# Prologue of the MLP pass: order of the first loads, the first high/low splits and the output-projection weight split

A Trainium2 kernel in raw Bass, reviewed for correctness before it was run.

## The reference

~~~python
import numpy as np
import jax
import jax.numpy as jnp
def _softmax(x, axis=-1):
    return jax.nn.softmax(x, axis=axis)
def _gelu(x):
    return jax.nn.gelu(x, approximate=True)
def _silu(x):
    return jax.nn.silu(x)
def _sigmoid(x):
    return jax.nn.sigmoid(x)
def _layernorm(x, axis=-1, eps=1e-05):
    m = jnp.mean(x, axis=axis, keepdims=True)
    v = jnp.var(x, axis=axis, keepdims=True)
    return (x - m) / jnp.sqrt(v + eps)
def _scatter_add(tgt, idx, src, axis=0):
    return tgt.at[idx].add(src)
def _segment_sum(src, seg, n):
    return jax.ops.segment_sum(src, seg, n)
kernel_name = 'mk_flamingo_gated_d1_seqx_r2_800faf'
def setup_inputs(seed: int=0):
    np.random.seed(seed)
    _w = jnp.asarray
    def _rec_inputs():
        import jax
        import jax.numpy as jnp
        _rk = jax.random.key(seed)
        x = 7.22e-05 + 1 * jax.random.normal(jax.random.fold_in(_rk, 1), (8, 512, 512), jnp.float32)
        _lenS = 512 - jax.random.randint(jax.random.fold_in(_rk, 7), (8,), 0, max(1, 512 // 4) + 1, jnp.int32)
        _lenS2 = 512 - jax.random.randint(jax.random.fold_in(_rk, 8), (8,), 0, max(1, 512 // 4) + 1, jnp.int32)
        _ctx_1024P = jax.random.normal(jax.random.fold_in(_rk, 11), (8, 16, 512), jnp.float32)
        _ctx_1024c = jax.random.dirichlet(jax.random.fold_in(_rk, 511), 0.3 * jnp.ones((16,), jnp.float32), (8, 512))
        _ctx_1024t = jnp.einsum('bsk,bkd->bsd', _ctx_1024c, _ctx_1024P)
        _ctx_1024t = _ctx_1024t * jax.lax.rsqrt(jnp.mean(jnp.square(_ctx_1024t)) + 1e-12) * 0.953939
        ctx_1024 = 4.13588e-05 + 0.999923 * (_ctx_1024t + 0.3 * jax.random.normal(jax.random.fold_in(_rk, 611), (8, 512, 512), jnp.float32))
        _g = jax.random.normal(jax.random.fold_in(_rk, 9001), (2, 1), jnp.float32)
        _g = jnp.sign(_g) * jnp.maximum(jnp.abs(_g), 1.0) + (_g == 0) * 1.0
        g_xattn = _g[0]
        g_ffn = _g[1]
        return (x, ctx_1024, g_xattn, g_ffn)
    x, ctx_1024, g_xattn, g_ffn = _rec_inputs()
    def _L0_xattn_setup():
        import jax, jax.numpy as jnp
        import numpy as np
        B, S, D, H, DK = (4, 1024, 512, 16, 64)
        def _proj(x, W, b):
            y = jnp.einsum('bsd,ed->bse', x, W) + b
            return y.reshape(x.shape[0], x.shape[1], H, DK).transpose(0, 2, 1, 3)
        key = jax.random.key(seed)
        ks = jax.random.split(key, 10)
        scale = 1.0 / np.sqrt(D)
        return {'input_Q': jax.random.normal(ks[0], (B, S, D), jnp.float32), 'input_K': jax.random.normal(ks[1], (B, S, D), jnp.float32), 'input_V': jax.random.normal(ks[2], (B, S, D), jnp.float32), 'Wq': jax.random.normal(ks[3], (H * DK, D), jnp.float32) * scale, 'bq': jax.random.normal(ks[4], (H * DK,), jnp.float32) * scale, 'Wk': jax.random.normal(ks[5], (H * DK, D), jnp.float32) * scale, 'bk': jax.random.normal(ks[6], (H * DK,), jnp.float32) * scale, 'Wv': jax.random.normal(ks[7], (H * DK, D), jnp.float32) * scale, 'bv': jax.random.normal(ks[8], (H * DK,), jnp.float32) * scale, 'Wo': jax.random.normal(ks[9], (D, H * DK), jnp.float32) * scale}
    _L0_xattn_all = _L0_xattn_setup()
    _L0_xattn_in = {k: v for k, v in _L0_xattn_all.items() if k in ('Wq', 'bq', 'Wk', 'bk', 'Wv', 'bv', 'Wo')}
    del _L0_xattn_all
    def _L0_ffn_setup():
        import jax, jax.numpy as jnp
        import numpy as np
        B, S, D_MODEL, D_HIDDEN = (4, 1024, 512, 2048)
        def act_quant(x):
            scale = 127.0 / jnp.clip(jnp.max(jnp.abs(x), axis=-1, keepdims=True), 1e-05)
            return jnp.clip(jnp.round(x * scale), -128, 127) / scale
        def weight_quant(w):
            scale = 1.0 / jnp.clip(jnp.mean(jnp.abs(w)), 1e-05)
            return jnp.clip(jnp.round(w * scale), -1, 1) / scale
        def bit_linear(x, w):
            xq = x + jax.lax.stop_gradient(act_quant(x) - x)
            wq = w + jax.lax.stop_gradient(weight_quant(w) - w)
            return jnp.einsum('bsd,hd->bsh', xq, wq)
        def depthwise_conv1d(x_bcl, w, b):
            y = jax.lax.conv_general_dilated(x_bcl, w, window_strides=(1,), padding=[(1, 1)], dimension_numbers=('NCH', 'OIH', 'NCH'), feature_group_count=x_bcl.shape[1])
            return y + b[None, :, None]
        key = jax.random.key(seed)
        ks = jax.random.split(key, 5)
        lim1 = 1.0 / np.sqrt(D_MODEL)
        lim2 = 1.0 / np.sqrt(D_HIDDEN)
        limc = 1.0 / np.sqrt(3.0)
        return {'x': jax.random.normal(ks[0], (B, S, D_MODEL), dtype=jnp.float32), 'w1': jax.random.uniform(ks[1], (D_HIDDEN, D_MODEL), jnp.float32, -lim1, lim1), 'conv_w': jax.random.uniform(ks[2], (D_HIDDEN, 1, 3), jnp.float32, -limc, limc), 'conv_b': jax.random.uniform(ks[3], (D_HIDDEN,), jnp.float32, -limc, limc), 'w2': jax.random.uniform(ks[4], (D_MODEL, D_HIDDEN), jnp.float32, -lim2, lim2)}
    _L0_ffn_all = _L0_ffn_setup()
    _L0_ffn_in = {k: v for k, v in _L0_ffn_all.items() if k in ('w1', 'conv_w', 'conv_b', 'w2')}
    del _L0_ffn_all
    return {'x': x, 'ctx_1024': ctx_1024, 'g_xattn': g_xattn, 'g_ffn': g_ffn, 'L0_xattn_Wq': _L0_xattn_in['Wq'], 'L0_xattn_bq': _L0_xattn_in['bq'], 'L0_xattn_Wk': _L0_xattn_in['Wk'], 'L0_xattn_bk': _L0_xattn_in['bk'], 'L0_xattn_Wv': _L0_xattn_in['Wv'], 'L0_xattn_bv': _L0_xattn_in['bv'], 'L0_xattn_Wo': _L0_xattn_in['Wo'], 'L0_ffn_w1': _L0_ffn_in['w1'], 'L0_ffn_conv_w': _L0_ffn_in['conv_w'], 'L0_ffn_conv_b': _L0_ffn_in['conv_b'], 'L0_ffn_w2': _L0_ffn_in['w2']}
def reference(x, ctx_1024, g_xattn, g_ffn, L0_xattn_Wq, L0_xattn_bq, L0_xattn_Wk, L0_xattn_bk, L0_xattn_Wv, L0_xattn_bv, L0_xattn_Wo, L0_ffn_w1, L0_ffn_conv_w, L0_ffn_conv_b, L0_ffn_w2):
    import jax
    import jax.numpy as jnp
    def _L0_xattn_ref(input_Q, input_K, input_V, Wq, bq, Wk, bk, Wv, bv, Wo):
        import jax, jax.numpy as jnp
        import numpy as np
        B, S, D, H, DK = (4, 1024, 512, 16, 64)
        def _proj(x, W, b):
            y = jnp.einsum('bsd,ed->bse', x, W) + b
            return y.reshape(x.shape[0], x.shape[1], H, DK).transpose(0, 2, 1, 3)
        Q = _proj(input_Q, Wq, bq)
        K = _proj(input_K, Wk, bk)
        V = _proj(input_V, Wv, bv)
        scores = jnp.einsum('bhqd,bhkd->bhqk', Q, K) / np.sqrt(DK).astype(np.float32)
        attn = jax.nn.softmax(scores, axis=-1)
        context = jnp.einsum('bhqk,bhkd->bhqd', attn, V)
        context = context.transpose(0, 2, 1, 3).reshape(input_Q.shape[0], -1, H * DK)
        return jnp.einsum('bse,de->bsd', context, Wo)
    def _L0_ffn_ref(x, w1, conv_w, conv_b, w2):
        import jax, jax.numpy as jnp
        import numpy as np
        B, S, D_MODEL, D_HIDDEN = (4, 1024, 512, 2048)
        def act_quant(x):
            scale = 127.0 / jnp.clip(jnp.max(jnp.abs(x), axis=-1, keepdims=True), 1e-05)
            return jnp.clip(jnp.round(x * scale), -128, 127) / scale
        def weight_quant(w):
            scale = 1.0 / jnp.clip(jnp.mean(jnp.abs(w)), 1e-05)
            return jnp.clip(jnp.round(w * scale), -1, 1) / scale
        def bit_linear(x, w):
            xq = x + jax.lax.stop_gradient(act_quant(x) - x)
            wq = w + jax.lax.stop_gradient(weight_quant(w) - w)
            return jnp.einsum('bsd,hd->bsh', xq, wq)
        def depthwise_conv1d(x_bcl, w, b):
            y = jax.lax.conv_general_dilated(x_bcl, w, window_strides=(1,), padding=[(1, 1)], dimension_numbers=('NCH', 'OIH', 'NCH'), feature_group_count=x_bcl.shape[1])
            return y + b[None, :, None]
        h = bit_linear(x, w1)
        h = depthwise_conv1d(h.transpose(0, 2, 1), conv_w, conv_b)
        h = h.transpose(0, 2, 1)
        h = jax.nn.silu(h)
        return bit_linear(h, w2)
    x = x + jnp.tanh(g_xattn[0]) * _L0_xattn_ref(_layernorm(x, axis=-1), ctx_1024, ctx_1024, L0_xattn_Wq, L0_xattn_bq, L0_xattn_Wk, L0_xattn_bk, L0_xattn_Wv, L0_xattn_bv, L0_xattn_Wo)
    x = x + jnp.tanh(g_ffn[0]) * _L0_ffn_ref(_layernorm(x, axis=-1), L0_ffn_w1, L0_ffn_conv_w, L0_ffn_conv_b, L0_ffn_w2)
    return x
_drawn_inputs = setup_inputs
def setup_inputs(seed=0):
    import zlib
    import numpy as np
    out = dict(_drawn_inputs(seed))
    spreads = {}
    factors = {'L0_xattn_bq': 6.805, 'L0_xattn_bk': 8.0}
    for name, (base, spread) in spreads.items():
        noise = np.random.default_rng([zlib.crc32(name.encode()), seed]).standard_normal(out[name].shape)
        drawn = base * np.exp(spread * noise) if base else spread * noise
        out[name] = jnp.asarray(drawn.astype(out[name].dtype))
    for name, factor in factors.items():
        out[name] = (out[name] * factor).astype(out[name].dtype)
    return out
~~~

## The kernel before

This version passed the check below.

Parts that the change does not touch are left out, as marked.

~~~python
from contextlib import ExitStack
import concourse.bass as bass
from concourse import mybir
P = 128
ALU = mybir.AluOpType
ACT = mybir.ActivationFunctionType
F32 = mybir.dt.float32
F32R = mybir.dt.float32r
BF16 = mybir.dt.bfloat16
AX_X = mybir.AxisListType.X
NB, S, D = 8, 512, 512
H, DK = 16, 64
HD = H * DK
F = 2048
DC = D // P
TC = S // P
NP = H // 2
FC = F // P
UP_AHEAD = 6
WP = 4
LN_EPS = 1e-5
QUANT_EPS = 1e-5
ROUND = 1.5 * 2.0**23
STAGES = 3
UNITS = 2 * H
TASKS = []
# ... lines 27 to 31 left out
SPLIT_CTX = {24: (0, 1), 25: (2,), 26: (3,)}
TASKS.sort(key=lambda t: t[:2])
FIRST_TASKS = [t for t in TASKS if t[4] == 1]
NFIRST, NTASKS = len(FIRST_TASKS), len(TASKS)
assert [t[2:4] for t in FIRST_TASKS] == [("X", 0), ("V", 0), ("X", 1), ("K", 0), ("X", 2), ("X", 3), ("Q", 0), ("V", 1)]
FIRST_AFTER = {3: (0,), 5: (1,), 7: (2,), 9: (3,), 10: (4,), 11: (5, 6, 7)}
# ... lines 38 to 54 left out
def attention_pass(nc, x, ctx_t, wq_t, wk_t, wv_t, bq, bk, bv, ident_dram, context_dram):
    with ExitStack() as stack:
        def sb(name, shape, dt):
            return stack.enter_context(nc.sbuf_tensor(name, shape, dt))
        def sem(name):
            return stack.enter_context(nc.semaphore(name))
        scores = stack.enter_context(nc.psum_tensor("scores", [P, 2, 2, S], F32))
        turned = stack.enter_context(nc.psum_tensor("turned", [P, 2, TC, P], F32))
        proj = stack.enter_context(nc.psum_tensor("proj", [P, S], F32))
        out_acc = stack.enter_context(nc.psum_tensor("out_acc", [P, S], F32))
# ... lines 65 to 141 left out
        def _(sp):
            sp.dma_start(x_sb[:], x[0].rearrange("(t p) d -> p t d", p=P)).then_inc(x_in, 16)
            sp.dma_start(ident[:], ident_dram).then_inc(consts_in, 16)
            sp.dma_start(bq_sb[:], bq).then_inc(consts_in, 16)
            sp.dma_start(bk_sb[:], bk).then_inc(consts_in, 16)
            sp.dma_start(bv_sb[:], bv).then_inc(consts_in, 16)
            for i, (w, c) in enumerate(order):
                wait(sp, weight_low, i + 1 - STAGES)
# ... lines 150 to 153 left out
            def copy_k(bt, count, pair, ahead):
# ... lines 155 to 157 left out
                sp.dma_start(kHH[0:64, a, 1].bitcast(F32), kHH[64:128, a, 1].bitcast(F32)).then_inc(k_copied[a], 16)
            copy_k(None, [t[2] for t in FIRST_TASKS].index("K") + 1, 0, 0)
            def body(bt):
                for u in range(UNITS):
# ... lines 162 to 187 left out
        def _(pool):
# ... lines 189 to 193 left out
            def context_low(base, c):
                pool.wait_ge(ct_high, base + c + 1)
                pool.tensor_tensor(ctL[:, c], ct_raw[:, c % 2], ctH[:, c].bitcast(F32), ALU.subtract).then_inc(ct_low, 1)
            def normalise(bt, u):
                for q in range(2):
# ... lines 199 to 215 left out
        def _(act):
            def copy_scaled(out, in_, scale):
                return act.activation(out, in_, ACT.Copy, scale=scale)
            def context_high(base, c, count):
                act.wait_ge(ct_in[c % 2], base * 8 + 16 * (c // 2 + 1))
                if count is not None:
                    act.wait_ge(task_done, count)
                act.copy(ctH[:, c], ct_raw[:, c % 2]).then_inc(ct_high, 1)
            def high_part(bt, count, kind, which, ahead):
                act.wait_ge(task_done, count)
                acc = bank(bt, count)
                if kind == "X":
                    dst = xnH[:, :, which * P:(which + 1) * P]
                    act.copy(dst, acc[:].rearrange("p (c q) -> p c q", c=DC)).then_inc(task_high, 1)
                elif kind == "V":
                    free_v(act, bt, which, ahead)
                    act.copy(v_part(which, 0), acc[:].rearrange("p (t h d) -> p t h d", t=2, h=4)).then_inc(task_high, 1)
                else:
                    free_pair(act, bt, which, ahead)
# ... lines 235 to 237 left out
                    act.activation(dst[64:128, a, 1], acc[64:128], ACT.Identity, bias=bias[64:128, which:which + 1]).then_inc(task_high, 1)
            act.wait_ge(consts_in, 64)
            act.mul(bq8[:], bq_sb[:], w_scale["q"]).then_inc(bias_scaled, 1)
            for c in (0, 1):
                context_high(0, c, None)
            for i, (w, c) in enumerate(order):
                act.wait_ge(stage_in[i % STAGES], 16 * (i // STAGES + 1))
                copy_scaled(weights[w][0][:, c], stage(i), w_scale[w]).then_inc(weight_high, 1)
                if i in (1, 2):
                    context_high(0, i + 1, None)
                if i == 4:
                    act.wait_ge(bias_scaled, 1)
                for n in FIRST_AFTER.get(i, ()):
                    high_part(None, n + 1, *FIRST_TASKS[n][2:4], 0)
            def exponentials(bt, u):
                act.wait_ge(max_done, bt.upto(UNITS, u + 1))
# ... lines 254 to 258 left out
            def turned_high(bt, u):
                for q in range(2):
                    act.wait_ge(turned_done, bt.upto(2 * UNITS, 2 * u + q + 1))
                    if u % 2 == 0 and q == 0:
                        wait(act, pv_done, bt.upto(H, u // 2))
                    act.copy(pt_tile(ptH, u, q), turned[:, q]).then_inc(pt_high, 1)
            def upper_rows(bt, h):
                act.wait_ge(pv_done, bt.upto(H, h + 1))
                wait(act, context_done, bt.upto(H, h))
                act.copy(low_rows[:], out_acc[64:128]).then_inc(low_rows_done, 1)
            exponentials(Batch(0), 0)
            def body(bt):
                for u in range(UNITS):
# ... lines 272 to 281 left out
                    if u in SPLIT_CTX and not bt.last:
                        last_reader = next(n for n, t in enumerate(TASKS) if t[2:] == ("K", NP - 1, 0))
                        for c in SPLIT_CTX[u]:
                            context_high(bt.b * DC + DC, c, task_count(bt, last_reader))
                if bt.last:
                    turned_high(bt, UNITS - 1)
# ... lines 288 to 290 left out
        def _(dve):
            def layer_norm_stats(n):
# ... lines 293 to 300 left out
                dve.wait_ge(mean_done, n + 1)
                dve.tensor_scalar(var_eps[:], mean_var[:, :, 1], LN_EPS, None, ALU.add).then_inc(var_done, 1)
            def layer_norm(n):
                dve.wait_ge(rstd_done, n + 1)
                for t in range(TC):
                    dve.tensor_scalar(x_sb[:, t], x_sb[:, t], mean_var[:, t, 0:1], rstd[:, t:t + 1],
                                      ALU.subtract, ALU.mult).then_inc(xn_done, 1)
            def low_part(bt, count, kind, which, ahead):
                dve.wait_ge(task_high, count)
                acc = bank(bt, count)
                if kind == "X":
                    cols = slice(which * P, (which + 1) * P)
                    dve.tensor_tensor(xnL[:, :, cols], acc[:].rearrange("p (c q) -> p c q", c=DC), xnH[:, :, cols].bitcast(F32),
                                      ALU.subtract).then_inc(task_low, 1)
                elif kind == "V":
                    for t in range(2):
                        src = acc[:, t * 4 * DK:(t + 1) * 4 * DK].rearrange("p (h d) -> p h d", h=4)
                        ins = dve.tensor_tensor(v_part(which, 1)[:, t], src, v_part(which, 0)[:, t].bitcast(F32), ALU.subtract)
                    ins.then_inc(task_low, 1)
                else:
# ... lines 321 to 324 left out
                    for head, rows in ((0, lo), (1, hi)):
                        ins = dve.scalar_tensor_tensor(dst[head], acc[rows], bias[rows, p], src[rows, a, head].bitcast(F32),
                                                       ALU.add, ALU.subtract)
                    ins.then_inc(task_low, 1)
            layer_norm_stats(0)
            for i, (w, c) in enumerate(order):
                dve.wait_ge(weight_high, i + 1)
                dve.scalar_tensor_tensor(weights[w][1][:, c], stage(i), w_scale[w],
                                         weights[w][0][:, c].bitcast(F32), ALU.mult, ALU.subtract).then_inc(weight_low, 1)
                if i == 0:
                    layer_norm(0)
                for n in FIRST_AFTER.get(i, ()):
                    low_part(None, n + 1, *FIRST_TASKS[n][2:4], 0)
            def row_max(bt, u):
                dve.wait_ge(scores_done, bt.upto(UNITS, u + 1))
# ... lines 340 to 345 left out
            def turned_low(bt, u):
                for q in range(2):
                    dve.wait_ge(pt_high, bt.upto(2 * UNITS, 2 * u + q + 1))
                    dve.tensor_tensor(pt_tile(ptL, u, q), turned[:, q], pt_tile(ptH, u, q).bitcast(F32), ALU.subtract).then_inc(pt_low, 1)
            def add_context(bt, h):
                dve.wait_ge(low_rows_done, bt.upto(H, h + 1))
# ... lines 352 to 381 left out
        def _(pe):
            def terms(high_low_a, high_low_b):
                (aH, aL), (bH, bL) = high_low_a, high_low_b
                return (aH, bH), (aL, bH), (aH, bL)
            def project(bt, count, kind, which, ahead, half=None):
                acc = bank(bt, count)
                if half != 1:
                    left = count - (2 if bt is None and kind != "Q" else 1)
                    wait(pe, task_high, left)
                    wait(pe, task_low, left)
                if kind == "X":
                    pe.wait_ge(xn_done, which + 1 if bt is None else bt.upto(TC, TC + which + 1))
                    for c in range(DC):
                        mm = pe.transpose(acc[:, c * P:(c + 1) * P], x_sb[:, which, c * P:(c + 1) * P], ident[:])
                elif kind == "V":
                    if ahead or bt is None:
                        pe.wait_ge(ct_low, DC if bt is None else bt.upto(DC, 2 * DC))
                    v = which // 2
                    for i in range(2):
# ... lines 401 to 408 left out
                else:
                    chunks = range(DC) if half is None else range(half * DC // 2, (half + 1) * DC // 2)
                    n = 3 * chunks[0]
                    for c in chunks:
# ... lines 413 to 415 left out
                if half != 0:
                    mm.then_inc(task_done, 1)
            pe.wait_ge(consts_in, 64)
            for n, t in enumerate(FIRST_TASKS):
                if t[2] in "VKQ":
                    pe.wait_ge(weight_low, arrived[t[2].lower()])
                project(None, n + 1, t[2], t[3], 0)
            def score(bt, u):
                h = u // 2
# ... lines 425 to 459 left out
            def body(bt):
                for u in range(UNITS):
# ... lines 462 to 473 left out
                    for n, kind, which, ahead in tasks_of(bt, u, 1):
                        project(bt, task_count(bt, n), kind, which, ahead, 1 if scores_first(u) else None)
                if bt.last:
                    turn(bt, UNITS - 1)
                    weigh(bt, H - 1)
            over_batches(pe, body)
def mlp_pass(nc, x, context_dram, wo_t, w1_t, w2_t, conv_w, conv_b, g_xattn, g_ffn, ident_dram, ident16_dram, out):
    with ExitStack() as stack:
        def sb(name, shape, dt):
            return stack.enter_context(nc.sbuf_tensor(name, shape, dt))
        def sem(name):
            return stack.enter_context(nc.semaphore(name))
        down_acc = stack.enter_context(nc.psum_tensor("down_acc", [P, TC, D], F32))
        wo_acc = stack.enter_context(nc.psum_tensor("wo_acc", [P, D], F32))
        up_acc = stack.enter_context(nc.psum_tensor("up_acc", [P, 2, S], F32))
        misc = stack.enter_context(nc.psum_tensor("misc", [P, S], F32))
        woH, woL = sb("woH", [P, NP, D], F32R), sb("woL", [P, NP, D], F32R)
        w1q, w2q = sb("w1q", [P, DC, F], BF16), sb("w2q", [P, FC, D], BF16)
        c_raw = sb("c_raw", [P, 2, S], F32)
        cH, cL = sb("cH", [P, NP, S], F32R), sb("cL", [P, NP, S], F32R)
# ... lines 494 to 505 left out
        taps, conv_bias = sb("taps", [P, FC, 3], F32), sb("conv_bias", [P, FC], F32)
        gates, tanh_gates = sb("gates", [P, 2], F32), sb("tanh_gates", [P, 2], F32)
        abs_sum, abs_total = sb("abs_sum", [P, 2, WP], F32), sb("abs_total", [P, 2], F32)
        w_mean, w_inv, down_gain = sb("w_mean", [P, 2], F32), sb("w_inv", [P, 2], F32), sb("down_gain", [P, 1], F32)
        stats, mean_var = sb("stats_m", [P, TC, 6], F32), sb("mean_var_m", [P, TC, 2], F32)
        var_eps, rstd, minus_half = sb("var_eps_m", [P, TC], F32), sb("rstd_m", [P, TC], F32), sb("minus_half_m", [P, TC], F32)
        up_max, up_step, up_inv, up_gain = (sb(n, [P, TC], F32) for n in ("up_max", "up_step", "up_inv", "up_gain"))
        down_max, down_step, down_inv, out_gain = (sb(n, [P, TC], F32) for n in ("down_max", "down_step", "down_inv", "out_gain"))
        consts_in, w_free = sem("consts_m"), sem("w_free")
        w_in = [sem(f"w_in{c}") for c in range(WP)]
        wo_in, wo_high, wo_low = sem("wo_in"), sem("wo_high"), sem("wo_low")
        w_summed, w_total, w_ready = sem("w_summed"), sem("w_total"), sem("w_ready")
        zeros_set, half_set, ones_set, gates_done = sem("zeros_set"), sem("half_set_m"), sem("ones_set"), sem("gates_done")
        c_in = [sem(f"c_in{i}") for i in range(2)]
        c_high, c_low = sem("c_high"), sem("c_low")
# ... lines 521 to 533 left out
        WO_AFTER = {UP_AHEAD + t + 1: t for t in range(1, TC)}
        ADD_AFTER = {UP_AHEAD + 1 + t: t for t in range(TC)}
        QUANTISE_AFTER = {UP_AHEAD + 2 + t: t for t in range(TC)}
        TURN_AFTER = {UP_AHEAD + 3 + t: t for t in range(TC)}
        SPLIT_AFTER = {11: (0, 1), 12: (2, 3), 13: (4, 5)}
        SPLIT_LAST = (6, 7)
        POOL_TAPS = (6, 7, 8, 9)
        right_tap = down_diag_sb[:].rearrange("p t k -> p (t k)")
        def conv_ready(n, f):
            if f in POOL_TAPS:
                return pool_conv_done, n * len(POOL_TAPS) + POOL_TAPS.index(f) + 1
            return conv_done, n * (FC - len(POOL_TAPS)) + sum(g not in POOL_TAPS for g in range(f + 1))
        OUT_AT = FC - TC
        stage = act_out[:].rearrange("p c s -> p (c s)")
        wo_stage = act_q[:].rearrange("p c s -> p (c s)").bitcast(F32).rearrange("p (c d) -> p c d", c=NP)
        block = stack.enter_context(nc.Block())
        def over_batches2(eng, body):
            body(Batch(0, first=True), 0)
            with eng.Fori(0, (NB - 4) // 2) as two:
                body(Batch(two * 2 + 1), 1)
                body(Batch(two * 2 + 2), 0)
            body(Batch(NB - 3), 1)
            body(Batch(NB - 2, two_ahead=False), 0)
            body(Batch(NB - 1, last=True, two_ahead=False), 1)
        @block.sync
        def _(sp):
            def load_context(n, c):
                wait(sp, c_low, n * NP + c - 1)
                sp.dma_start(c_raw[:, c % 2], context_dram[n * NP + c]).then_inc(c_in[c % 2], 16)
            def load_x(n, par, t):
                rows = x[n].rearrange("(t p) d -> t p d", p=P)
                sp.dma_start(x1[:, par, t], rows[t]).then_inc(x_in[t], 16)
            w1_stage = stage.rearrange("p (c f) -> p c f", c=DC)
            w2_stage = stage.rearrange("p (c d) -> p c d", c=FC)
            sp.dma_start(gates[:, 0:1], g_xattn).then_inc(consts_in, 16)
            sp.dma_start(gates[:, 1:2], g_ffn).then_inc(consts_in, 16)
            for c in range(WP):
                sp.dma_start(w1_stage[:, c], w1_t[c * P:(c + 1) * P, :]).then_inc(w_in[c], 16)
            sp.dma_start(ident[:], ident_dram).then_inc(consts_in, 16)
            sp.dma_start(ident16[:], ident16_dram).then_inc(consts_in, 16)
            sp.dma_start(taps[:], conv_w).then_inc(consts_in, 16)
            sp.dma_start(conv_bias[:], conv_b).then_inc(consts_in, 16)
            sp.dma_start(wo_stage, wo_t.rearrange("(c p) d -> p c d", p=P)).then_inc(wo_in, 16)
            for c in range(2):
                load_context(0, c)
            for t in range(TC):
                load_x(0, 0, t)
            for c in range(2, NP):
                load_context(0, c)
            sp.wait_ge(w_free, 1)
            for c in range(WP):
                n = FC // WP
                sp.dma_start(w2_stage[:, c * n:(c + 1) * n], w2_t[c * n * P:(c + 1) * n * P, :].rearrange("(c p) d -> p c d", p=P)).then_inc(w_in[c], 16)
            for t in range(TC):
                load_x(1, 1, t)
            for c in range(NP):
                load_context(1, c)
            def body(bt, par):
                if bt.two_ahead:
                    for c in range(NP):
                        load_context(bt.b + 2, c)
                for t in range(TC):
                    sp.wait_ge(out_done, bt.upto(TC, t + 1))
                    rows = out[bt.b].rearrange("(t p) d -> t p d", p=P)
                    sp.dma_start(rows[t], act_out[:, OUT_AT + t]).then_inc(stored[t], 16)
                    if bt.two_ahead:
                        load_x(bt.b + 2, par, t)
            over_batches2(sp, body)
            for t in range(TC):
                sp.wait_ge(stored[t], 16 * NB)
        @block.gpsimd
        def _(pool):
            pool.memset(minus_half[:], -0.5).then_inc(half_set, 1)
            pool.memset(ones[:], 1.0).then_inc(ones_set, 1)
            pool.memset(hidden[:], 0.0).then_inc(zeros_set, 1)
            pool.wait_ge(half_set, 1)
            def context_low(n, c):
                pool.wait_ge(c_high, n * NP + c + 1)
                pool.tensor_tensor(cL[:, c], c_raw[:, c % 2], cH[:, c].bitcast(F32), ALU.subtract).then_inc(c_low, 1)
            def inverse_deviation(n, t):
                pool.wait_ge(var_done, n * TC + t + 1)
                pool.tensor_tensor(rstd[:, t:t + 1], var_eps[:, t:t + 1], minus_half[:, t:t + 1], ALU.pow).then_inc(rstd_done, 1)
# ... lines 616 to 624 left out
                if f in POOL_TAPS:
                    pool.wait_ge(right_product_done, n * len(POOL_TAPS) + POOL_TAPS.index(f) + 1)
                    wait_apart(pool, left_added, n * FC + f + 1)
                    pool.tensor_tensor(conv[:, f % 2], conv[:, f % 2], right_tap, ALU.add).then_inc(pool_conv_done, 1)
            for f in range(UP_AHEAD):
                add_left_tap(0, f)
            def body(bt, par):
                for f in range(UP_AHEAD, FC):
                    add_left_tap(bt.b, f)
                    if f in SPLIT_AFTER and bt.two_ahead:
                        for c in SPLIT_AFTER[f]:
                            context_low(bt.b + 2, c)
                    if f in ADD_AFTER and not bt.last:
                        inverse_deviation(bt.b + 1, ADD_AFTER[f])
                if not bt.last:
                    add_left_tap(bt.b + 1, 0)
                    add_left_tap(bt.b + 1, 1)
                if bt.two_ahead:
                    for c in SPLIT_LAST:
                        context_low(bt.b + 2, c)
                pool.wait_ge(down_quant_done, bt.upto(1, 1))
                for f in range(1, FC, 2):
                    pool.tensor_tensor(act_out[:, f], act_out[:, f], down_quant[:], ALU.mult).then_inc(scaled_odd, 1)
                    if 1 < f // 2 + 1 < UP_AHEAD and not bt.last:
                        add_left_tap(bt.b + 1, f // 2 + 1)
            over_batches2(pool, body)
        @block.scalar
        def _(act):
            def magnitudes(i, c, junk):
                act.wait_ge(w_in[c], 16 * (i + 1))
                piece = slice(c * D * F // P // WP, (c + 1) * D * F // P // WP)
                junk = junk[:].rearrange("p c s -> p (c s)")
                act.activation(junk[:, piece], stage[:, piece], ACT.Abs, accum_out=abs_sum[:, i, c:c + 1]).then_inc(w_summed, 1)
            for c in range(WP):
                magnitudes(0, c, w1q)
            act.wait_ge(consts_in, 96)
            act.activation(tanh_gates[:], gates[:], ACT.Tanh).then_inc(gates_done, 1)
            act.wait_ge(wo_in, 16)
            act.copy(woH[:], wo_stage).then_inc(wo_high, 1)
            def context_high(n, c, count):
                act.wait_ge(c_in[c % 2], 64 * n + 16 * (c // 2 + 1))
                wait(act, wo_done, count)
                act.copy(cH[:, c], c_raw[:, c % 2]).then_inc(c_high, 1)
            def copy_xqT(n, par, t):
                act.wait_ge(xqT_turned, n * TC + t + 1)
                cols = misc[:].bitcast(BF16)[:, 0:D].rearrange("p (c q) -> p c q", c=DC)
                act.copy(xqT[:, par, :, t * P:(t + 1) * P], cols).then_inc(xqT_done, 1)
            def copy_up_scale(n):
                act.wait_ge(up_spread, n + 1)
                wait(act, hidden_done, n * FC)
                act.copy(up_scale[:], misc[:]).then_inc(up_scale_done, 1)
            for c in range(NP):
                context_high(0, c, 0)
            for t in range(TC):
                copy_xqT(0, 0, t)
                if t == 1:
                    for c in range(WP):
                        magnitudes(1, c, w2q)
            copy_up_scale(0)
            for c in range(NP):
                context_high(1, c, TC)
            def tap_products(n, f):
                act.wait_ge(hidden_done, n * FC + f + 1)
                act.activation(left_tap[:, f % 2], hidden[:, f % 4, 0:S], ACT.Copy, scale=taps[:, f, 0:1])
                wait(act, act_done, n * FC + f - 1)
                act.activation(conv[:, f % 2], hidden[:, f % 4, 1:S + 1], ACT.Identity, bias=conv_bias[:, f:f + 1],
                               scale=taps[:, f, 1:2]).then_inc(products_done, 1)
                if f in POOL_TAPS:
                    if f > POOL_TAPS[0]:
                        act.wait_ge(*conv_ready(n, f - 1))
                    act.activation(right_tap, hidden[:, f % 4, 2:S + 2], ACT.Copy, scale=taps[:, f, 2:3]).then_inc(right_product_done, 1)
            def silu(n, f, first=False):
                act.wait_ge(*conv_ready(n, f))
                if first:
                    if f == 0:
                        act.wait_ge(w_free, 2)
                elif f < UP_AHEAD:
                    act.wait_ge(act_q_done, n * FC - FC + f + 1)
                elif f == UP_AHEAD:
                    act.wait_ge(act_q_done, n * FC)
                if f >= OUT_AT:
                    wait(act, stored[f - OUT_AT], n * 16)
                act.activation(act_out[:, f], conv[:, f % 2], ACT.Silu).then_inc(act_done, 1)
            for f in range(UP_AHEAD):
                if f >= 2:
                    silu(0, f - 2, True)
                tap_products(0, f)
            def body(bt, par):
                for f in range(UP_AHEAD, FC):
                    silu(bt.b, f - 2, bt.first)
                    tap_products(bt.b, f)
                    if f in SPLIT_AFTER and bt.two_ahead:
                        for c in SPLIT_AFTER[f]:
                            context_high(bt.b + 2, c, bt.upto(TC, 2 * TC))
                    if f in TURN_AFTER and not bt.last:
                        copy_xqT(bt.b + 1, 1 - par, TURN_AFTER[f])
# ... lines 721 to 726 left out
                if bt.two_ahead:
                    for c in SPLIT_LAST:
                        context_high(bt.b + 2, c, bt.upto(TC, 2 * TC))
                if not bt.last:
                    tap_products(bt.b + 1, 1)
                act.wait_ge(down_spread, bt.upto(1, 1))
                wait(act, scaled_even, bt.upto(FC // 2, 0))
                wait(act, scaled_odd, bt.upto(FC // 2, 0))
                act.copy(down_quant[:], misc[:]).then_inc(down_quant_done, 1)
                if not bt.last:
                    for f in range(2, UP_AHEAD):
# ... lines 738 to 741 left out
        def _(dve):
            class Chain:
                def __init__(self, before):
                    self.before, self.n = before, 0
                def then(self, ins, apart=False):
                    self.n += 1
                    ins.then_inc(dve_step, 1)
                    (wait_apart if apart else wait)(dve, dve_step, self.before + self.n)
            def add_attention(chain, n, par, t):
                dve.wait_ge(wo_done, n * TC + t + 1)
                dve.wait_ge(x_in[t], (n + 1) * 16)
                dve.scalar_tensor_tensor(x1[:, par, t], wo_acc[:] if t == 0 else down_acc[:, t], tanh_gates[:, 0:1], x1[:, par, t], ALU.mult, ALU.add).then_inc(x1_done, 1)
                dve.wait_ge(x1_done, n * TC + t + 1)
                chain.then(dve.bn_stats(stats[:, t], x1[:, par, t]), apart=True)
                chain.then(dve.bn_aggr(mean_var[:, t], stats[:, t]))
                dve.tensor_scalar(var_eps[:, t:t + 1], mean_var[:, t, 1:2], LN_EPS, None, ALU.add).then_inc(var_done, 1)
            def quantise_tile(chain, n, par, t):
                dve.wait_ge(rstd_done, n * TC + t + 1)
                wait(dve, xq_done, n * TC + t)
                tile, col = xn[:], slice(t, t + 1)
                chain.then(dve.tensor_scalar(tile, x1[:, par, t], mean_var[:, t, 0:1], rstd[:, col], ALU.subtract, ALU.mult))
                chain.then(dve.tensor_reduce(up_max[:, col], tile, AX_X, ALU.max, apply_absolute_value=True))
                chain.then(dve.tensor_scalar(up_step[:, col], up_max[:, col], QUANT_EPS, 1 / 127, ALU.max, ALU.mult))
                chain.then(dve.reciprocal(up_inv[:, col], up_step[:, col]))
                dve.tensor_scalar(up_gain[:, col], up_step[:, col], w_mean[:, 0:1], None, ALU.mult)
                chain.then(dve.tensor_scalar(tile, tile, up_inv[:, col], ROUND, ALU.mult, ALU.add))
                wait(dve, xqT_turned, n * TC + t + 1 - TC)
                dve.tensor_scalar(xq[:, t], tile, ROUND, None, ALU.subtract).then_inc(xq_done, 1)
                if t == 0:
                    wait(dve, up_scale_done, n)
                ins = dve.tensor_scalar(up_diag_sb[:, t], ident[:], up_gain[:, col], None, ALU.mult)
                if t == TC - 1:
                    ins.then_inc(up_diag, 1)
            head = Chain(0)
            def quantise_weight(i, wq):
                dve.wait_ge(w_total, i + 1)
                head.then(dve.tensor_reduce(abs_total[:, i:i + 1], down_acc[:, 0, i * WP:(i + 1) * WP], AX_X, ALU.add))
                head.then(dve.tensor_scalar(w_mean[:, i:i + 1], abs_total[:, i:i + 1], 1.0 / (D * F), QUANT_EPS, ALU.mult, ALU.max))
                head.then(dve.reciprocal(w_inv[:, i:i + 1], w_mean[:, i:i + 1]))
                head.then(dve.tensor_scalar(stage, stage, w_inv[:, i:i + 1], ROUND, ALU.mult, ALU.add))
                wq = wq[:].rearrange("p c s -> p (c s)")
                dve.tensor_scalar(wq, stage, ROUND, 1.0, ALU.subtract, ALU.min).then_inc(w_free, 1)
                dve.wait_ge(w_free, i + 1)
                dve.tensor_scalar(wq, wq, -1.0, None, ALU.max).then_inc(w_ready, 1)
            quantise_weight(0, w1q)
            dve.wait_ge(consts_in, 96)
            dve.wait_ge(zeros_set, 1)
            dve.wait_ge(wo_high, 1)
            dve.tensor_tensor(woL[:], wo_stage, woH[:].bitcast(F32), ALU.subtract).then_inc(wo_low, 1)
            dve.wait_ge(gates_done, 1)
            for t in range(TC):
                add_attention(head, 0, 0, t)
                quantise_tile(head, 0, 0, t)
            quantise_weight(1, w2q)
            head.then(dve.tensor_scalar(down_gain[:], w_mean[:, 1:2], tanh_gates[:, 1:2], None, ALU.mult))
            HEAD = head.n
            OWN, AHEAD = 6, 7 * TC
            def scale_hidden(n, f):
                dve.wait_ge(up_done, n * FC + f + 1)
                if f == 0:
                    dve.wait_ge(up_scale_done, n + 1)
                if f >= 4:
                    wait(dve, *conv_ready(n, f - 4))
                else:
                    wait(dve, *conv_ready(n - 1, f - 4 + FC))
                dve.tensor_tensor(hidden[:, f % 4, 1:S + 1], up_acc[:, f % 2], up_scale[:], ALU.mult).then_inc(hidden_done, 1)
            def add_right_tap(n, f):
                if f in POOL_TAPS:
                    return
                dve.wait_ge(left_added, n * FC + f + 1)
                dve.scalar_tensor_tensor(conv[:, f % 2], hidden[:, f % 4, 2:S + 2], taps[:, f, 2:3], conv[:, f % 2],
                                         ALU.mult, ALU.add).then_inc(conv_done, 1)
            for f in range(UP_AHEAD):
                if f >= 2:
                    add_right_tap(0, f - 2)
                scale_hidden(0, f)
            def largest(dst, begin, end):
                return dve.tensor_reduce(dst, act_out[:, begin:end].rearrange("p f s -> p s f"), AX_X, ALU.max,
                                         apply_absolute_value=True)
            def body(bt, par):
                chain = Chain(bt.upto(OWN + AHEAD, HEAD))
                for f in range(UP_AHEAD, FC):
# ... lines 824 to 849 left out
                for t in range(TC):
                    ins = dve.tensor_scalar(down_diag_sb[:, t], ident[:], down_inv[:, t:t + 1], None, ALU.mult)
                ins.then_inc(down_diag, 1)
                dve.tensor_scalar(out_gain[:], down_step[:], down_gain[:], None, ALU.mult)
                if not bt.last:
                    add_right_tap(bt.b + 1, 0)
                    scale_hidden(bt.b + 1, 2)
                dve.wait_ge(down_quant_done, bt.upto(1, 1))
                for f in range(0, FC, 2):
# ... lines 859 to 862 left out
                    wait_apart(dve, scaled_even, bt.upto(FC // 2, f // 2 + 1))
                    dve.tensor_scalar(act_q[:, f], act_out[:, f], ROUND, ROUND, ALU.add, ALU.subtract).then_inc(act_q_done, 1)
                    wait_apart(dve, scaled_odd, bt.upto(FC // 2, f // 2 + 1))
                    dve.tensor_scalar(act_q[:, f + 1], act_out[:, f + 1], ROUND, ROUND, ALU.add, ALU.subtract).then_inc(act_q_done, 1)
                if not bt.last:
                    assert chain.n == OWN + AHEAD
# ... lines 869 to 874 left out
        def _(pe):
            def wo_tile(n, t):
# ... lines 877 to 883 left out
                for c in range(NP):
                    for a, b in ((cH, woH), (cL, woH), (cH, woL)):
                        mm = pe.matmul(acc, a[:, c, t * P:(t + 1) * P], b[:, c], start=(i == 0), stop=(i == 3 * NP - 1))
                        i += 1
# ... lines 888 to 902 left out
            def total_magnitude(i):
                pe.wait_ge(w_summed, (i + 1) * WP)
                pe.matmul(down_acc[:, 0, i * WP:(i + 1) * WP], ones[:], abs_sum[:, i], start=True, stop=True).then_inc(w_total, 1)
            pe.wait_ge(ones_set, 1)
            total_magnitude(0)
            pe.wait_ge(consts_in, 96)
            pe.wait_ge(wo_low, 1)
            for t in range(TC):
                wo_tile(0, t)
# ... lines 912 to 916 left out
            def up(n, par, f):
                wait(pe, hidden_done, n * FC + f - 1)
                for c in range(DC):
                    mm = pe.matmul(up_acc[:, f % 2], w1q[:, c, f * P:(f + 1) * P], xqT[:, par, c], start=(c == 0), stop=(c == DC - 1))
                mm.then_inc(up_done, 1)
            pe.wait_ge(w_ready, 1)
# ... lines 923 to 968 left out
def gated_cross_attention_block(nc, x, ctx_t, wq_t, wk_t, wv_t, bq, bk, bv, wo_t, w1_t, w2_t, conv_w, conv_b,
                                g_xattn, g_ffn, ident, ident16, out):
    context_dram = nc.dram_tensor("context_dram", [NB * NP, P, S], F32).ap()
    attention_pass(nc, x, ctx_t, wq_t, wk_t, wv_t, bq, bk, bv, ident, context_dram)
    mlp_pass(nc, x, context_dram, wo_t, w1_t, w2_t, conv_w, conv_b, g_xattn, g_ffn, ident, ident16, out)
def kernel(x, ctx_1024, g_xattn, g_ffn, L0_xattn_Wq, L0_xattn_bq, L0_xattn_Wk, L0_xattn_bk, L0_xattn_Wv, L0_xattn_bv,
           L0_xattn_Wo, L0_ffn_w1, L0_ffn_conv_w, L0_ffn_conv_b, L0_ffn_w2):
# ... lines 976 to 979 left out
    def turned(a, *axes):
        return np.ascontiguousarray(np.transpose(np.asarray(a), axes or None))
    arrays = {
        "x": np.ascontiguousarray(x),
# ... lines 984 to 986 left out
        "bv": turned(np.reshape(L0_xattn_bv, (H, DK))),
        "wo_t": turned(L0_xattn_Wo), "w1_t": turned(L0_ffn_w1), "w2_t": turned(L0_ffn_w2),
        "conv_w": turned(np.reshape(L0_ffn_conv_w, (FC, P, 3)), 1, 0, 2),
        "conv_b": turned(np.reshape(L0_ffn_conv_b, (FC, P))),
# ... lines 991 to 996 left out
    args = {name: nc.dram_tensor(f"in_{name}", a.shape, mybir.dt.from_np(a.dtype), kind="ExternalInput").ap()
            for name, a in arrays.items()}
    out = nc.dram_tensor("out_x", (NB, S, D), F32, kind="ExternalOutput").ap()
# ... lines 1000 to 1003 left out
~~~

## The change

The change shortens the start of the second pass by letting batch 0's context chunks arrive between the four pieces of `w1`. ScalarE then alternates between summing weight magnitudes and making the high parts of the context. The output-projection weight is loaded sooner. Its low part is computed inside the first weight quantisation, so that TensorE can begin its projection tiles before the quantised `w1` is finished.

~~~diff
--- before.py
+++ after.py
@@ -568,19 +568,21 @@
             sp.dma_start(gates[:, 0:1], g_xattn).then_inc(consts_in, 16)
             sp.dma_start(gates[:, 1:2], g_ffn).then_inc(consts_in, 16)
             for c in range(WP):
                 sp.dma_start(w1_stage[:, c], w1_t[c * P:(c + 1) * P, :]).then_inc(w_in[c], 16)
+                if c == 0:
+                    load_context(0, 0)
+                load_context(0, c + 1)
+            sp.dma_start(wo_stage, wo_t.rearrange("(c p) d -> p c d", p=P)).then_inc(wo_in, 16)
+            load_context(0, WP + 1)
             sp.dma_start(ident[:], ident_dram).then_inc(consts_in, 16)
             sp.dma_start(ident16[:], ident16_dram).then_inc(consts_in, 16)
             sp.dma_start(taps[:], conv_w).then_inc(consts_in, 16)
             sp.dma_start(conv_bias[:], conv_b).then_inc(consts_in, 16)
-            sp.dma_start(wo_stage, wo_t.rearrange("(c p) d -> p c d", p=P)).then_inc(wo_in, 16)
-            for c in range(2):
+            for c in range(WP + 2, NP):
                 load_context(0, c)
             for t in range(TC):
                 load_x(0, 0, t)
-            for c in range(2, NP):
-                load_context(0, c)
             sp.wait_ge(w_free, 1)
             for c in range(WP):
                 n = FC // WP
                 sp.dma_start(w2_stage[:, c * n:(c + 1) * n], w2_t[c * n * P:(c + 1) * n * P, :].rearrange("(c p) d -> p c d", p=P)).then_inc(w_in[c], 16)
@@ -654,14 +656,8 @@
                 act.wait_ge(w_in[c], 16 * (i + 1))
                 piece = slice(c * D * F // P // WP, (c + 1) * D * F // P // WP)
                 junk = junk[:].rearrange("p c s -> p (c s)")
                 act.activation(junk[:, piece], stage[:, piece], ACT.Abs, accum_out=abs_sum[:, i, c:c + 1]).then_inc(w_summed, 1)
-            for c in range(WP):
-                magnitudes(0, c, w1q)
-            act.wait_ge(consts_in, 96)
-            act.activation(tanh_gates[:], gates[:], ACT.Tanh).then_inc(gates_done, 1)
-            act.wait_ge(wo_in, 16)
-            act.copy(woH[:], wo_stage).then_inc(wo_high, 1)
             def context_high(n, c, count):
                 act.wait_ge(c_in[c % 2], 64 * n + 16 * (c // 2 + 1))
                 wait(act, wo_done, count)
                 act.copy(cH[:, c], c_raw[:, c % 2]).then_inc(c_high, 1)
@@ -672,9 +668,17 @@
             def copy_up_scale(n):
                 act.wait_ge(up_spread, n + 1)
                 wait(act, hidden_done, n * FC)
                 act.copy(up_scale[:], misc[:]).then_inc(up_scale_done, 1)
-            for c in range(NP):
+            for c in range(WP):
+                magnitudes(0, c, w1q)
+                context_high(0, c, 0)
+            context_high(0, WP, 0)
+            act.wait_ge(consts_in, 96)
+            act.activation(tanh_gates[:], gates[:], ACT.Tanh).then_inc(gates_done, 1)
+            act.wait_ge(wo_in, 16)
+            act.copy(woH[:], wo_stage).then_inc(wo_high, 1)
+            for c in range(WP + 1, NP):
                 context_high(0, c, 0)
             for t in range(TC):
                 copy_xqT(0, 0, t)
                 if t == 1:
@@ -772,23 +776,26 @@
                 ins = dve.tensor_scalar(up_diag_sb[:, t], ident[:], up_gain[:, col], None, ALU.mult)
                 if t == TC - 1:
                     ins.then_inc(up_diag, 1)
             head = Chain(0)
-            def quantise_weight(i, wq):
+            def quantise_weight(i, wq, between=None):
                 dve.wait_ge(w_total, i + 1)
                 head.then(dve.tensor_reduce(abs_total[:, i:i + 1], down_acc[:, 0, i * WP:(i + 1) * WP], AX_X, ALU.add))
                 head.then(dve.tensor_scalar(w_mean[:, i:i + 1], abs_total[:, i:i + 1], 1.0 / (D * F), QUANT_EPS, ALU.mult, ALU.max))
                 head.then(dve.reciprocal(w_inv[:, i:i + 1], w_mean[:, i:i + 1]))
                 head.then(dve.tensor_scalar(stage, stage, w_inv[:, i:i + 1], ROUND, ALU.mult, ALU.add))
+                if between:
+                    between()
                 wq = wq[:].rearrange("p c s -> p (c s)")
                 dve.tensor_scalar(wq, stage, ROUND, 1.0, ALU.subtract, ALU.min).then_inc(w_free, 1)
                 dve.wait_ge(w_free, i + 1)
                 dve.tensor_scalar(wq, wq, -1.0, None, ALU.max).then_inc(w_ready, 1)
-            quantise_weight(0, w1q)
+            def split_wo():
+                dve.wait_ge(wo_high, 1)
+                dve.tensor_tensor(woL[:], wo_stage, woH[:].bitcast(F32), ALU.subtract).then_inc(wo_low, 1)
+            quantise_weight(0, w1q, between=split_wo)
             dve.wait_ge(consts_in, 96)
             dve.wait_ge(zeros_set, 1)
-            dve.wait_ge(wo_high, 1)
-            dve.tensor_tensor(woL[:], wo_stage, woH[:].bitcast(F32), ALU.subtract).then_inc(wo_low, 1)
             dve.wait_ge(gates_done, 1)
             for t in range(TC):
                 add_attention(head, 0, 0, t)
                 quantise_tile(head, 0, 0, t)
~~~

## The check

The check is the build for the chip, then a run in the instruction-level simulator with its race detector on. The run must end, and the outputs must be finite and agree with the reference within bounds. The ways it can end:

A. it passes
B. a data race: two accesses to the same memory (SBUF, PSUM or DRAM) that nothing orders, a PSUM bank conflict among them
C. a semaphore race: a wait that different increments can meet, or an increment or clear that is not ordered with a wait and can change what the wait sees
D. deadlock or hang: instructions wait on each other for ever, whether the build finds the cycle, the simulator stops, or the run times out
E. NaN or inf turns up in an output or on the way
F. wrong values: finite, but they differ from the reference by more than the check allows
G. a read of memory that was never written or still holds another tile's data, or an access out of bounds
H. the build refuses the kernel: no space, an operand or instruction that the hardware rules do not allow, or a check of the builder such as low-precision accumulation
I. the chip stops the program with an error

## The review, before the run

The change only reorders three instruction streams, so the main risks are a wait cycle and an order that the old sequence gave for free.

**Wait cycle between sync, ScalarE and GpSimd.** This is the place that deserves the least trust. `load_context(0, c)` waits for `c_low >= c - 1`, and sync now reaches such waits while `w1` pieces are still unissued.
- Sync issues w1[0], ctx0 and ctx1 without waiting, then w1[1]. ctx2 needs `c_low` 1, so ScalarE must finish `magnitudes(0, 0)` and `context_high(0, 0)`. Both inputs are already issued.
- After w1[2], ctx3 needs `c_low` 2. That is ScalarE through ctx1, behind `magnitudes(0, 1)`; w1[1] is issued.
- After w1[3], ctx4 needs 3, which is ScalarE through ctx2, behind w1[2].
- After `wo_stage`, ctx5 needs 4, which is ScalarE through ctx3, behind w1[3].
- The last four constants follow. ScalarE's `act.wait_ge(consts_in, 96)` stands after ctx4, and everything sync needs to reach the constants ends at ctx3. All six constant loads sum to 96.
- ctx6 needs 5 (ctx4). ctx7 needs 6 (ctx5), which sits behind the constants and `wo_in`, both issued earlier.

No step needs a later one. GpSimd needs `c_high` for these splits. Its prologue is partly elided, but the split of batch 0 must precede the deviation work that depends on it.

**VectorE's new wait.** `split_wo` waits for `wo_high` inside `quantise_weight(0, ...)`, before `w_free`. Sync waits for `w_free` only after all context, constant, `wo` and x loads of batch 0. ScalarE's path to `woH` needs neither `w_free` nor VectorE. TensorE runs `total_magnitude(0)` before it waits for `wo_low`. No cycle.

**`c_raw` reuse.** ScalarE's read increments `c_high`; GpSimd waits for that, reads, then increments `c_low`. The load of chunk c waits for the split of chunk c-2, which covers both readers.

**`c_in` counts.** Chunks 0, 2, 4, 6 give 16 to 64 on one semaphore and the odd chunks do the same on the other. Each load follows the consumption of the one before it on its semaphore. Chunks 0 to 7 are each loaded once and split once, in order, so batch 1's base of 64 still holds.

**`stage`.** The in-place scaling still follows all four magnitude reads through `w_summed` and `w_total`, and `head.then` waits for it before `between()`. The `w2` load still waits for `w_free`, raised by the last reader.

**`wo_stage` and `act_q`.** ScalarE reads under `wo_in`. VectorE reads after `wo_high`, which implies the load has landed. `act_q` is rewritten only in the main body.

**What `wo_low` used to imply.** It formerly came after the whole of `quantise_weight(0)`. TensorE does not rely on that for `w1q`: it has its own `pe.wait_ge(w_ready, 1)` before `up`. The VectorE read of `down_acc[:, 0]` completes in the first chained step, before `wo_low`, so no PSUM bank conflict opens with the projection tiles.

**What `c_high` used to imply.** It no longer means `woH` or the tanh is done. TensorE takes the weights under `wo_low` and VectorE waits for `gates_done`.

**Step counter.** `split_wo` does not use the chain, so `HEAD` and all later `dve_step` waits are unchanged.

**DRAM.** Sync had no wait before the first context loads in the old version either, so the relation to the first pass is the same.

**Python order and numerics.** `load_context`, `context_high` and `split_wo` are defined before use. Operands, dtypes and arithmetic are identical. Magnitude pieces keep separate `accum_out` columns, so the copies between them do not mix sums.

Chances: A 93%, B 2%, C 1%, D 2%, E 0.5%, F 0.5%, G 0.5%, H 0.5%, I 0%.

Forecast: A

## The result

The version failed with a semaphore race.

~~~text
SemaphoreRace: DVE (I-10506) waits for semaphore $156 x_in_m0 >= 16, which can be met by SP (I-8330) (incremented it to 16) and also by SP (I-8339) (incremented it to 32): on hardware the wait may pass after either.
~~~

## The repair

A later version passed the same check. Against the failing version:

~~~diff
--- before.py
+++ after.py
@@ -561,33 +561,33 @@
                 wait(sp, c_low, n * NP + c - 1)
                 sp.dma_start(c_raw[:, c % 2], context_dram[n * NP + c]).then_inc(c_in[c % 2], 16)
             def load_x(n, par, t):
                 rows = x[n].rearrange("(t p) d -> t p d", p=P)
                 sp.dma_start(x1[:, par, t], rows[t]).then_inc(x_in[t], 16)
             w1_stage = stage.rearrange("p (c f) -> p c f", c=DC)
             w2_stage = stage.rearrange("p (c d) -> p c d", c=FC)
             sp.dma_start(gates[:, 0:1], g_xattn).then_inc(consts_in, 16)
             sp.dma_start(gates[:, 1:2], g_ffn).then_inc(consts_in, 16)
+            sp.dma_start(ident[:], ident_dram).then_inc(consts_in, 16)
+            sp.dma_start(ident16[:], ident16_dram).then_inc(consts_in, 16)
+            sp.dma_start(taps[:], conv_w).then_inc(consts_in, 16)
+            sp.dma_start(conv_bias[:], conv_b).then_inc(consts_in, 16)
             for c in range(WP):
                 sp.dma_start(w1_stage[:, c], w1_t[c * P:(c + 1) * P, :]).then_inc(w_in[c], 16)
                 if c == 0:
                     load_context(0, 0)
                 load_context(0, c + 1)
             sp.dma_start(wo_stage, wo_t.rearrange("(c p) d -> p c d", p=P)).then_inc(wo_in, 16)
             load_context(0, WP + 1)
-            sp.dma_start(ident[:], ident_dram).then_inc(consts_in, 16)
-            sp.dma_start(ident16[:], ident16_dram).then_inc(consts_in, 16)
-            sp.dma_start(taps[:], conv_w).then_inc(consts_in, 16)
-            sp.dma_start(conv_bias[:], conv_b).then_inc(consts_in, 16)
+            for t in range(TC):
+                load_x(0, 0, t)
             for c in range(WP + 2, NP):
                 load_context(0, c)
-            for t in range(TC):
-                load_x(0, 0, t)
             sp.wait_ge(w_free, 1)
             for c in range(WP):
                 n = FC // WP
                 sp.dma_start(w2_stage[:, c * n:(c + 1) * n], w2_t[c * n * P:(c + 1) * n * P, :].rearrange("(c p) d -> p c d", p=P)).then_inc(w_in[c], 16)
             for t in range(TC):
                 load_x(1, 1, t)
             for c in range(NP):
                 load_context(1, c)
             def body(bt, par):
~~~

## Which parts matter

Each of these was run through the same check:

- only the part of the repair at lines 570 to 570 (from `for c in range(WP):`) of the failing version: failed with a semaphore race, as before
- only the part of the repair at lines 577 to 584 (from `sp.dma_start(ident[:], ident_dram).then_inc(consts_in, 16)`) of the failing version: deadlocked ("DeadlockException: Deadlock detected! / simulate(): machine quiescent with 32 timeline(s) still parked — deadlock: /   core 0 I-10493: parked on SemWait { wait: SyncWait { sync_type: semaphore, id: 143, ant_name: Some("wo_high"), wait_mode: sem_ge_imm, wait_value: Some(1), wait_reg: None }, receive_overhead_ns: 7 }")

## Why

**The two increments.** `load_x(n, par, t)` raises `x_in[t]` by 16 for each batch. SP issues batch 0's loads, then only `sp.wait_ge(w_free, 1)` and the four `w2` loads, then `load_x(1, 1, t)`.

The numbers in the message fit this order. Counting one id per instruction from I-8330, batch 0's four x loads are I-8330 to I-8333, the wait is 8334, the `w2` loads are 8335 to 8338, and `load_x(1, 1, 0)` is I-8339. The values agree: I-8330 raises `x_in_m0` to 16 and I-8339 raises it to 32.

**The wait.** VectorE waits for 16 in `add_attention(head, 0, 0, 0)`. That call comes after `quantise_weight(0, ...)`, which raises `w_free`. So the SP wait on `w_free` does not hold I-8339 back until VectorE has passed its `x_in` wait. This was equally true before the change.

**What the change removed.** In `add_attention`, `dve.wait_ge(wo_done, n * TC + t + 1)` stands before the `x_in` wait. The projection tile behind `wo_done` multiplies all `NP` chunks of `cH` and `cL`. VectorE therefore arrives only after context chunk 7 has landed and been split.

The old SP order was x loads, then chunks 2 to 7. The x loads stood in front of chunk 7 on the same queue, so chunk 7's completion covered them and the count of 16 was already settled when VectorE looked.

The failing order is chunks 6 and 7, then the x loads, with nothing after them that VectorE waits for before `x_in`. Only the semaphore itself now tells VectorE about I-8330, and I-8339 is free to add to the same count.

**The repair.** By the code, the operative lines are those that move `for t in range(TC): load_x(0, 0, t)` in front of `for c in range(WP + 2, NP)`. Chunks 6 and 7 again follow the x loads, and the old chain through `wo_done` returns. It orders the first load before the wait, so it is more than a way to quiet the checker. It still leaves I-8339 unordered with that wait.

Moving the four constant loads ahead of `w1` touches `consts_in`, not `x_in`, and by the code has no part in this race.

**The part runs.** They do not isolate the cure.
- The part at line 570 alone issues the constants twice, so `consts_in` would rise to 160. It leaves the x loads after chunk 7. It failed with a semaphore race, but its message is not printed, so it may concern `x_in` or `consts_in`.
- The part at lines 577 to 584 deletes the only loads of those four constants and leaves the two `gates` loads, so `consts_in` stops at 32. In `split_wo`, VectorE waits `dve.wait_ge(wo_high, 1)` ahead of the weight's last steps. On ScalarE, `act.wait_ge(consts_in, 96)` stands ahead of `act.copy(woH[:], wo_stage)`, the only source of `wo_high`. VectorE thus waits for ScalarE, and ScalarE waits for constants that are never loaded. This deadlock says nothing about the moved x loads.

Moving only the x loop before chunks 6 and 7, with the constants left in place, should satisfy the check (not run).

**Not settled.** The checker's rule for ordering DMAs of one queue is inferred from the versions that pass and the one that fails. `wo_tile`'s own waits are left out of the printed code.

## On a chip

It could do harm: "DMA: Bandwidth & Descriptors" in the Trainium skill says that two DMAs in flight on one semaphore can fill its count before the first has fully landed, and VectorE would then read stale `x1[:, 0, t]`. The same page says an increment lands only after every earlier write from its SDMA engine, and by its rule these 128-partition loads use all 16 engines, so chunk 7 behind the x loads does give real protection. How often the failing order would go wrong, with the `w2` loads between the two x loads, nothing shown measures.

## The review in hindsight

The review named the right kind of risk, "an order that the old sequence gave for free", but its paragraphs on what a signal used to imply cover `wo_low` and `c_high`. It never examined `x_in`, although the diff moves `load_x(0, 0, t)` from before chunks 2 to 7 to after all of them.

The sentence that came nearest was "Sync waits for `w_free` only after all context, constant, `wo` and x loads of batch 0." It is true, and it rightly helped to rule out a cycle. But it shows that the loads are issued, not that they have landed or that VectorE has passed its wait.

The printed code showed the gap. `load_x(1, 1, t)` follows `sp.wait_ge(w_free, 1)`, and `quantise_weight(0, ...)` raises `w_free` before `add_attention` waits on `x_in`. The next question was what else tells VectorE that the first x load is done. The only chain in the printed code was `wo_done` through chunks 2 to 7, and the diff puts all of them in front of the x loads. The review counted `c_in` increments carefully but made no such count for `x_in`, and gave C 1%.

## What to carry to other kernels

When a change reorders DMA issues on one queue, list every semaphore that two of the moved or neighbouring loads share, and ask for each wait whether a later load's increment can arrive before the wait has passed. A DMA issued later on the same queue may be what proved an earlier one complete, so moving the earlier one behind it can remove an order that no line states. If nothing else orders the two loads, make the issuing engine wait for the earlier load's full count before it issues the later one, or give each load in flight its own semaphore, as the skill's DMA page advises.
